# Waits ahead of the GpSimd scatters and the expert-block loads: a small GpSimd multiply before each group of indirect DMAs, and the xT wait moved from the sync queue to the vector engine's meta stage

A Trainium2 kernel in raw Bass, reviewed for correctness before it was run.

## The reference

~~~python
import numpy as np
import jax
import jax.numpy as jnp
def _softmax(x, axis=-1):
    return jax.nn.softmax(x, axis=axis)
def _gelu(x):
    return jax.nn.gelu(x, approximate=True)
def _silu(x):
    return jax.nn.silu(x)
def _sigmoid(x):
    return jax.nn.sigmoid(x)
def _layernorm(x, axis=-1, eps=1e-05):
    m = jnp.mean(x, axis=axis, keepdims=True)
    v = jnp.var(x, axis=axis, keepdims=True)
    return (x - m) / jnp.sqrt(v + eps)
def _scatter_add(tgt, idx, src, axis=0):
    return tgt.at[idx].add(src)
def _segment_sum(src, seg, n):
    return jax.ops.segment_sum(src, seg, n)
kernel_name = 'mk_conv_attn_hybrid_d2_conv_nhwc512_r4_dab20a'
def setup_inputs(seed: int=0):
    np.random.seed(seed)
    _w = jnp.asarray
    def _rec_inputs():
        import jax
        import jax.numpy as jnp
        _gk = jax.random.key(seed)
        x = -0.000125 + 0.9999 * jax.random.normal(jax.random.fold_in(_gk, 1), (32, 16, 32, 128), jnp.float32)
        return x
    x = _rec_inputs()
    def _L0_conv_setup():
        import jax, jax.numpy as jnp
        import numpy as np
        EMB = 128
        HEADS = 8
        N_AGENTS = 16
        SAMPLES = 5
        B, T = (32, 32)
        NEG = -1000000000.0
        key = jax.random.key(seed)
        ks = jax.random.split(key, 12)
        s = 1.0 / np.sqrt(EMB)
        inp = {'x': jax.random.normal(ks[0], (B, N_AGENTS, T, EMB), jnp.float32), 'coalition': jax.random.permutation(ks[1], N_AGENTS).astype(jnp.int32), 'masks': jax.random.randint(ks[2], (SAMPLES, N_AGENTS, N_AGENTS), 0, 2, jnp.int32), 'agent_temporal_mask': jnp.ones((B, T), jnp.int32), 'emb_W': jax.random.normal(ks[3], (N_AGENTS, EMB), jnp.float32), 'Wq': jax.random.uniform(ks[4], (EMB, EMB), jnp.float32, -s, s), 'bq': jnp.zeros((EMB,), jnp.float32), 'Wk': jax.random.uniform(ks[5], (EMB, EMB), jnp.float32, -s, s), 'bk': jnp.zeros((EMB,), jnp.float32), 'Wv': jax.random.uniform(ks[6], (EMB, EMB), jnp.float32, -s, s), 'bv': jnp.zeros((EMB,), jnp.float32), 'Wo': jax.random.uniform(ks[7], (EMB, EMB), jnp.float32, -s, s), 'bo': jnp.zeros((EMB,), jnp.float32)}
        return inp
    _L0_conv_all = _L0_conv_setup()
    _L0_conv_in = {k: v for k, v in _L0_conv_all.items() if k in ('coalition', 'masks', 'agent_temporal_mask', 'emb_W', 'Wq', 'bq', 'Wk', 'bk', 'Wv', 'bv', 'Wo', 'bo')}
    del _L0_conv_all
    def _L1_attn_setup():
        import jax, jax.numpy as jnp
        import numpy as np
        EPS = 1e-06
        H = 8
        def _feature_map(t):
            return jax.nn.elu(t) + 1.0
        key = jax.random.key(seed)
        ks = jax.random.split(key, 4)
        B, L, C = (4, 4096, 128)
        scale = 1.0 / np.sqrt(C)
        x = jax.random.normal(ks[0], (B, L, C), dtype=jnp.float32)
        Wq = jax.random.normal(ks[1], (C, C), dtype=jnp.float32) * scale
        Wk = jax.random.normal(ks[2], (C, C), dtype=jnp.float32) * scale
        Wv = jax.random.normal(ks[3], (C, C), dtype=jnp.float32) * scale
        bq = jnp.zeros((C,), dtype=jnp.float32)
        bk = jnp.zeros((C,), dtype=jnp.float32)
        bv = jnp.zeros((C,), dtype=jnp.float32)
        return {'x': x, 'Wq': Wq, 'bq': bq, 'Wk': Wk, 'bk': bk, 'Wv': Wv, 'bv': bv}
    _L1_attn_all = _L1_attn_setup()
    _L1_attn_in = {k: v for k, v in _L1_attn_all.items() if k in ('Wq', 'bq', 'Wk', 'bk', 'Wv', 'bv')}
    del _L1_attn_all
    def _L1_ffn_setup():
        import jax, jax.numpy as jnp
        import numpy as np
        TOP_K = 2
        def quick_gelu(x):
            return x * jax.nn.sigmoid(1.702 * x)
        key = jax.random.key(seed)
        ks = jax.random.split(key, 6)
        B, S, H, I, E = (8, 1024, 128, 256, 8)
        s_h = 1.0 / np.sqrt(H).astype(np.float32)
        s_i = 1.0 / np.sqrt(I).astype(np.float32)
        return {'hidden_states': jax.random.normal(ks[0], (B, S, H), jnp.float32), 'router_w': jax.random.normal(ks[1], (H, E), jnp.float32) * s_h, 'router_b': jnp.zeros((E,), jnp.float32), 'gate_up_proj': jax.random.normal(ks[2], (E, H, 2 * I), jnp.float32) * s_h, 'gate_up_proj_bias': jnp.zeros((E, 2 * I), jnp.float32), 'down_proj': jax.random.normal(ks[3], (E, I, H), jnp.float32) * s_i, 'down_proj_bias': jnp.zeros((E, H), jnp.float32)}
    _L1_ffn_all = _L1_ffn_setup()
    _L1_ffn_in = {k: v for k, v in _L1_ffn_all.items() if k in ('router_w', 'router_b', 'gate_up_proj', 'gate_up_proj_bias', 'down_proj', 'down_proj_bias')}
    del _L1_ffn_all
    return {'x': x, 'L0_conv_coalition': _L0_conv_in['coalition'], 'L0_conv_masks': _L0_conv_in['masks'], 'L0_conv_agent_temporal_mask': _L0_conv_in['agent_temporal_mask'], 'L0_conv_emb_W': _L0_conv_in['emb_W'], 'L0_conv_Wq': _L0_conv_in['Wq'], 'L0_conv_bq': _L0_conv_in['bq'], 'L0_conv_Wk': _L0_conv_in['Wk'], 'L0_conv_bk': _L0_conv_in['bk'], 'L0_conv_Wv': _L0_conv_in['Wv'], 'L0_conv_bv': _L0_conv_in['bv'], 'L0_conv_Wo': _L0_conv_in['Wo'], 'L0_conv_bo': _L0_conv_in['bo'], 'L1_attn_Wq': _L1_attn_in['Wq'], 'L1_attn_bq': _L1_attn_in['bq'], 'L1_attn_Wk': _L1_attn_in['Wk'], 'L1_attn_bk': _L1_attn_in['bk'], 'L1_attn_Wv': _L1_attn_in['Wv'], 'L1_attn_bv': _L1_attn_in['bv'], 'L1_ffn_router_w': _L1_ffn_in['router_w'], 'L1_ffn_router_b': _L1_ffn_in['router_b'], 'L1_ffn_gate_up_proj': _L1_ffn_in['gate_up_proj'], 'L1_ffn_gate_up_proj_bias': _L1_ffn_in['gate_up_proj_bias'], 'L1_ffn_down_proj': _L1_ffn_in['down_proj'], 'L1_ffn_down_proj_bias': _L1_ffn_in['down_proj_bias']}
def reference(x, L0_conv_coalition, L0_conv_masks, L0_conv_agent_temporal_mask, L0_conv_emb_W, L0_conv_Wq, L0_conv_bq, L0_conv_Wk, L0_conv_bk, L0_conv_Wv, L0_conv_bv, L0_conv_Wo, L0_conv_bo, L1_attn_Wq, L1_attn_bq, L1_attn_Wk, L1_attn_bk, L1_attn_Wv, L1_attn_bv, L1_ffn_router_w, L1_ffn_router_b, L1_ffn_gate_up_proj, L1_ffn_gate_up_proj_bias, L1_ffn_down_proj, L1_ffn_down_proj_bias):
    import jax
    import jax.numpy as jnp
    def _L0_conv_ref(x, coalition, masks, agent_temporal_mask, emb_W, Wq, bq, Wk, bk, Wv, bv, Wo, bo):
        import jax, jax.numpy as jnp
        import numpy as np
        EMB = 128
        HEADS = 8
        N_AGENTS = 16
        SAMPLES = 5
        B, T = (32, 32)
        NEG = -1000000000.0
        b, n_a, t, e = x.shape
        hd = e // HEADS
        xi = jnp.transpose(x, (0, 2, 1, 3)).reshape(b * t, n_a, e)
        xi = xi + emb_W[coalition][None, :, :]
        def proj(W, bias):
            y = jnp.einsum('bae,ef->baf', xi, W) + bias
            return y.reshape(b * t, n_a, HEADS, hd).transpose(0, 2, 1, 3)
        q, k, v = (proj(Wq, bq), proj(Wk, bk), proj(Wv, bv))
        scores = jnp.einsum('bhqd,bhkd->bhqk', q, k) / jnp.sqrt(jnp.float32(hd))
        eye = jnp.eye(n_a, dtype=jnp.float32)
        m = masks.astype(jnp.float32) * (1.0 - eye) + eye
        masked = jnp.where(m[:, None, None, :, :] > 0, scores[None], NEG)
        attn = jax.nn.softmax(masked, axis=-1)
        out_h = jnp.einsum('sbhqk,bhkd->bhqd', attn, v) / SAMPLES
        out = out_h.transpose(0, 2, 1, 3).reshape(b * t, n_a, e)
        out = jnp.einsum('bae,ef->baf', out, Wo) + bo
        return out.reshape(b, t, n_a, e).transpose(0, 2, 1, 3)
    def _L1_attn_ref(x, Wq, bq, Wk, bk, Wv, bv):
        import jax, jax.numpy as jnp
        import numpy as np
        EPS = 1e-06
        H = 8
        def _feature_map(t):
            return jax.nn.elu(t) + 1.0
        B, L, C = x.shape
        D = C // H
        q = (x @ Wq + bq).reshape(B, L, H, D)
        k = (x @ Wk + bk).reshape(B, L, H, D)
        v = (x @ Wv + bv).reshape(B, L, H, D)
        Q = _feature_map(q)
        K = _feature_map(k)
        S = v.shape[1]
        v_scaled = v / S
        KV = jnp.einsum('nshd,nshv->nhdv', K, v_scaled)
        Z = 1.0 / (jnp.einsum('nlhd,nhd->nlh', Q, K.sum(axis=1)) + EPS)
        out = jnp.einsum('nlhd,nhdv,nlh->nlhv', Q, KV, Z) * S
        return out.reshape(B, L, C)
    def _L1_ffn_ref(hidden_states, router_w, router_b, gate_up_proj, gate_up_proj_bias, down_proj, down_proj_bias):
        import jax, jax.numpy as jnp
        import numpy as np
        TOP_K = 2
        def quick_gelu(x):
            return x * jax.nn.sigmoid(1.702 * x)
        B, S, H = hidden_states.shape
        E = router_b.shape[0]
        x = hidden_states.reshape(-1, H)
        T = x.shape[0]
        logits = x @ router_w + router_b
        top_w, sel = jax.lax.top_k(logits, TOP_K)
        top_w = jax.nn.softmax(top_w, axis=-1)
        tok_w = jnp.zeros((T, E), x.dtype).at[jnp.arange(T)[:, None], sel].add(top_w)
        def body(acc, params):
            Wgu, bgu, Wd, bd, w_e = params
            gu = x @ Wgu + bgu
            gate, up = jnp.split(gu, 2, axis=-1)
            act = (up + 1.0) * quick_gelu(gate)
            out = act @ Wd + bd
            return (acc + out * w_e[:, None], None)
        acc0 = jnp.zeros((T, H), x.dtype)
        acc, _ = jax.lax.scan(body, acc0, (gate_up_proj, gate_up_proj_bias, down_proj, down_proj_bias, tok_w.T))
        return acc.reshape(B, S, H)
    def _gn(v, G=32, eps=1e-05):
        B_, H_, W_, C_ = v.shape
        g = v.reshape(B_, H_, W_, G, C_ // G)
        m = jnp.mean(g, axis=(1, 2, 4), keepdims=True)
        s = jnp.var(g, axis=(1, 2, 4), keepdims=True)
        return ((g - m) / jnp.sqrt(s + eps)).reshape(v.shape)
    def _ln_c(v, eps=1e-06):
        m = jnp.mean(v, axis=-1, keepdims=True)
        s = jnp.var(v, axis=-1, keepdims=True)
        return (v - m) / jnp.sqrt(s + eps)
    def _ln_t(v, eps=1e-05):
        m = jnp.mean(v, axis=-1, keepdims=True)
        s = jnp.var(v, axis=-1, keepdims=True)
        return (v - m) / jnp.sqrt(s + eps)
    def _to_tokens(v):
        B_, H_, W_, C_ = v.shape
        return v.reshape(B_, H_ * W_, C_)
    def _from_tokens(t, like):
        return t.reshape(like.shape)
    x = x + _L0_conv_ref(_gn(x), L0_conv_coalition, L0_conv_masks, L0_conv_agent_temporal_mask, L0_conv_emb_W, L0_conv_Wq, L0_conv_bq, L0_conv_Wk, L0_conv_bk, L0_conv_Wv, L0_conv_bv, L0_conv_Wo, L0_conv_bo)
    t = _to_tokens(x)
    t = t + _L1_attn_ref(_ln_t(t), L1_attn_Wq, L1_attn_bq, L1_attn_Wk, L1_attn_bk, L1_attn_Wv, L1_attn_bv)
    t = t + _L1_ffn_ref(_ln_t(t), L1_ffn_router_w, L1_ffn_router_b, L1_ffn_gate_up_proj, L1_ffn_gate_up_proj_bias, L1_ffn_down_proj, L1_ffn_down_proj_bias)
    x = _from_tokens(t, x)
    return x
_drawn_inputs = setup_inputs
def setup_inputs(seed=0):
    import zlib
    import numpy as np
    out = dict(_drawn_inputs(seed))
    spreads = {'L0_conv_bq': (0.0, 0.1),
     'L0_conv_bk': (0.0, 0.8),
     'L0_conv_bv': (0.0, 0.1),
     'L0_conv_bo': (0.0, 0.1),
     'L1_attn_bq': (0.0, 0.509),
     'L1_attn_bk': (0.0, 0.672),
     'L1_attn_bv': (0.0, 0.1),
     'L1_ffn_router_b': (0.0, 0.1),
     'L1_ffn_gate_up_proj_bias': (0.0, 0.1),
     'L1_ffn_down_proj_bias': (0.0, 0.1)}
    factors = {}
    for name, (base, spread) in spreads.items():
        noise = np.random.default_rng([zlib.crc32(name.encode()), seed]).standard_normal(out[name].shape)
        drawn = base * np.exp(spread * noise) if base else spread * noise
        out[name] = jnp.asarray(drawn.astype(out[name].dtype))
    for name, factor in factors.items():
        out[name] = (out[name] * factor).astype(out[name].dtype)
    return out
~~~

## The kernel before

This version passed the check below.

Parts that the change does not touch are left out, as marked.

~~~python
from contextlib import ExitStack
from types import SimpleNamespace
import numpy as np
import concourse.bass as bass
from concourse import mybir
F32, F16, I32 = mybir.dt.float32, mybir.dt.float16, mybir.dt.int32
ALU = mybir.AluOpType
ACT = mybir.ActivationFunctionType
AX = mybir.AxisListType
P = 128
B, A, T, C = 32, 16, 32, 128
H, HD = 8, 16
S = 5
TILES = A * T // P
TOK = A * T
PAIRS = B // 2
WS = 64.0
GN_EPS, LN_EPS, ATT_EPS = 1e-5, 1e-5, 1e-6
TABLE_STEP = 18
E, I = 8, 256
BLOCK = 256
REGION = B * TOK + BLOCK
BLOCKS = 2 * B * TOK // BLOCK + E
ROW = C + 4
LN_STEPS, ROUTE_STEPS, PLACE_STEPS = 7, 22, 15
NO_SLOT = 1e6
SP_ = 64
CONST = {}
def _constants():
# ... lines 30 to 40 left out
    put(0, "eye_qk", np.tile(np.eye(A), (S, 1)))
# ... lines 42 to 44 left out
    put(1, "rank_of", np.tile(float(E) - np.arange(E), (P, 8)))
    put(1, "region", np.tile(np.arange(E) * float(REGION), (P, 8)))
    put(1, "block_no", np.tile(np.arange(BLOCKS) * 1.0, (P, 1)))
# ... lines 48 to 50 left out
EARLY, LATE = _constants()
# ... lines 52 to 73 left out
def agent_attention(nc, cst, resid, ones16, x, coalition, masks, emb_W, Wq, bq, Wk, bk, Wv, bv, Wo, bo, consts):
    with ExitStack() as ctx:
        def sb(name, shape, dt=F32):
            return ctx.enter_context(nc.sbuf_tensor(name, shape, dt))
        def sem(name):
            return ctx.enter_context(nc.semaphore(name))
# ... lines 80 to 107 left out
        gtmp = carve([P, 2, B])
        half = carve([P, B])
        rstd = sb("rstd", [P, B])
        nmr = carve([P, B])
# ... lines 112 to 133 left out
        ps = ctx.enter_context(nc.psum_tensor("ps", [P, 8, TOK], F32))
        bank_xy, bank_q, bank_k, bank_vo, bank_s, bank_t, bank_d = (ps[:, n, :] for n in range(7))
        s = SimpleNamespace(**{n: sem(n) for n in """
            consts_in weights_in masks_in coal_in emb_in resid_in gx0_in gx1_in gx2_in gx3_in x0_in x1_in
            setup_v spread_done half_set setup_pe gT_psum gst_done gvar_done gsum_done gmean_psum rstd_done shift_done
            xT_psum xi_done xh_done xl_done q_psum k_psum v_psum q32_done qh_done ql_done k32_done kh_done
            kl_done v32_done vh_done vl_done bdq_done s_psum rmax_done sm_done e_done et_psum et_done d_psum
            recip_done w_psum p_done ph_done pl_done bdp_done o_psum o32_done ot_psum ot32_done oth_done
            otl_done y_psum x1_done out_done""".split()})
        gx_in, x_in = [s.gx0_in, s.gx1_in, s.gx2_in, s.gx3_in], [s.x0_in, s.x1_in]
        block = ctx.enter_context(nc.Block())
        @block.sync
        def _(sp):
# ... lines 147 to 168 left out
            with sp.Fori(1, PAIRS) as m:
                second_pass(m)
        @block.gpsimd
        def _(pool):
            g = nc.gpsimd
            g.memset(half[:], -0.5).then_inc(s.half_set, 1)
            pool.wait_ge(s.coal_in, 16)
            g.indirect_dma_start(emb16[:], None, emb_W, bass.IndirectOffsetOnAxis(ap=coal[:], axis=0)).then_inc(s.emb_in, 16)
            pool.wait_ge(s.half_set, 1)
            pool.wait_ge(s.gvar_done, 1)
            g.tensor_tensor(rstd[:], gtmp[:, 1, :], half[:], ALU.pow).then_inc(s.rstd_done, 1)
            def low(dst, full, high, full_done, high_done, done, n, free, freed):
                need(pool, full_done, n + 1)
                need(pool, high_done, n + 1)
                need(pool, free, freed)
                g.tensor_tensor(dst, full, high, ALU.subtract).then_inc(done, 1)
            def xl(b, u):
# ... lines 186 to 196 left out
            def body(m, on):
# ... lines 198 to 212 left out
                if on(3):
                    otl(e + 1, 1)
            pipelined(pool, PAIRS, 4, body)
        @block.scalar
        def _(act):
# ... lines 218 to 301 left out
        def _(pe):
# ... lines 303 to 327 left out
            pe.wait_ge(s.spread_done, 1)
            def xT(b, u):
                need(pe, x_in[u], 16 * (b // 2 + 1) if isinstance(b, int) else 8 * (b - u + 2))
                need(pe, s.xi_done, b)
# ... lines 332 to 423 left out
            def body(m, on):
                b, c, d, e = 2 * m, 2 * m - 2, 2 * m - 4, 2 * m - 6
                if on(0):
                    xT(b, 0)
                if on(1):
                    qk(c, 0)
                if on(0):
                    xT(b + 1, 1)
                if on(2):
                    weights(m - 2)
# ... lines 434 to 460 left out
        def _(dve):
# ... lines 462 to 488 left out
            step(v.tensor_scalar(brow[:], brow[:], WS, None, ALU.mult))
            row = brow[:].rearrange("p (o c) -> p o c", o=1).to_broadcast([1, TILES, C])
            hi, lo = (bo_hl[r:r + 1, :].rearrange("p (o c) -> p o c", o=TILES) for r in (0, 32))
            step(v.tensor_copy(hi, row))
            step(v.tensor_copy(lo, row))
            step(v.tensor_tensor(brow[:], brow[:], bo_hl[0:1, 0:C], ALU.subtract))
            step(v.tensor_copy(lo, row))
            with dve.Fori(0, B // 4) as m:
                for u in range(4):
# ... lines 498 to 523 left out
            def xi_(b, u):
# ... lines 525 to 527 left out
                v.scalar_tensor_tensor(xi[:, u, :].rearrange("p (t a) -> p t a", a=A), bank_xy.rearrange("p (a t) -> p t a", a=A),
                                       rstd[:, bass.ds(b, 1)],
                                       shift[:, bass.ds(b, 1), :].to_broadcast([P, T, A]), ALU.mult, ALU.add).then_inc(s.xi_done, 1)
            def shifted(c, u):
                need(dve, s.s_psum, c + 1)
# ... lines 533 to 569 left out
                if on(2):
                    spread(bdp[:, 1], phl[:, 1], [(s.ph_done, d + 2), (s.pl_done, d + 2)], s.o_psum, d, s.bdp_done)
                if on(1):
                    need(dve, s.d_psum, m)
                    need(dve, s.w_psum, m - 1)
                    v.reciprocal(recip[:].rearrange("p n g -> p (n g)"), bank_d).then_inc(s.recip_done, 1)
                if on(0):
                    spread(bdq[:, 0], qhl[:, 0], [(s.qh_done, b + 1), (s.ql_done, b + 1)], s.s_psum, b - 1, s.bdq_done)
                if on(3):
                    if isinstance(m, int) and m == 3:
                        pass
                    add(e, 0)
                if on(0):
                    spread(bdq[:, 1], qhl[:, 1], [(s.qh_done, b + 2), (s.ql_done, b + 2)], s.s_psum, b, s.bdq_done)
                if on(3):
                    add(e + 1, 1)
            dve.wait_ge(s.resid_in, 16 * B)
            pipelined(dve, PAIRS, 4, body)
def chain(eng, sem, base):
    done = [0]
    def step(ins, wait=True):
        ins.then_inc(sem, 1)
        done[0] += 1
        if wait:
            eng.wait_ge(sem, base + done[0])
    return step
def token_mixer(nc, cst, resid, ones16, ident, late, ffn, rows_dram, Wq, bq, Wk, bk, Wv, bv, router_w, router_b,
                gate_up, gate_up_bias, down, down_bias):
    rank_of = const(cst, "rank_of")
    w1_hl, b1_hl, w2_hl, b2_hl = ffn["w1_hl"], ffn["b1_hl"], ffn["w2_hl"], ffn["b2_hl"]
    with ExitStack() as ctx:
        def sb(name, shape, dt=F32):
            return ctx.enter_context(nc.sbuf_tensor(name, shape, dt))
        wq = sb("m_wq", [P, C])
        wkv = sb("m_wkv", [P, 2, C])
        wr = sb("m_wr", [P, E])
        bq_col = sb("m_bq", [P, 1])
        bkv_f = sb("m_bkv_f", [1, 2, C])
        bkv_t = sb("m_bkv_t", [1, 2, C])
        bkv_hl = sb("m_bkv_hl", [64, 2, 2 * C], F16)
        rb = sb("m_rb", [P, E])
        w1_f = sb("m_w1_f", [P, E, 2 * I])
        w2_f = sb("m_w2_f", [P, E, 2, C])
        b1_f = sb("m_b1_f", [1, E * 2 * I])
        b2_f = sb("m_b2_f", [1, E * C])
        before16 = sb("m_before16", [P, P], F16)
        half = sb("m_half", [P, 8])
        st6 = sb("m_st6", [P, 2, 8, 6])
        stw = sb("m_stw", [P, 2, 6, 8])
        xn = sb("m_xn", [P, 2, TOK])
        xt = sb("m_xt", [P, 2, TOK])
        ef = sb("m_ef", [P, 2, TOK])
        rf = sb("m_rf", [P, 2, TOK])
        qf = sb("m_qf", [P, 2, TOK])
        kf = sb("m_kf", [P, 2, TOK])
        vo = sb("m_vo", [P, 2, TILES, C + 2])
        kv = sb("m_kv", [P, 2, C + H])
        den = sb("m_den", [P, 2, TILES, H])
        mix = sb("m_mix", [P, TOK])
        xn2 = sb("m_xn2", [P, 2, TOK])
        xt2 = sb("m_xt2", [P, 2, TOK])
        rows = sb("m_rows", [P, 4, TILES, ROW])
        place = sb("m_place", [P, 4, TILES, 2], I32)
        lg = sb("m_lg", [P, 8, E])
        oh = sb("m_oh", [P, 2, 8, E])
        tmp = sb("m_tmp", [P, 2, 8, E])
        best = sb("m_best", [P, 8, 8])
        oh16 = sb("m_oh16", [P, 8, E], F16)
        ahead16 = sb("m_ahead16", [P, 9, E], F16)
        spot = sb("m_spot", [P, 8, E])
        ps = ctx.enter_context(nc.psum_tensor("m_ps", [P, 8, TOK], F32))
        bank_x, bank_q, banks_kv, bank_s, banks_o, bank_r = ps[:, 0], ps[:, 1], ps[:, 2:4], ps[:, 4], ps[:, 5:7], ps[:, 7]
        s = SimpleNamespace(**{n: ctx.enter_context(nc.semaphore("m_" + n)) for n in """
            small_in w1_in w2_in b_in set_v set_a set_g kv_bias w1f_done w1h_done
            stat1 stat2 pow1 pow2 norm1 xT xt_done q_psum kv_psum qe_done ke_done v_done qf_done kf_done
            s_psum kv_done o_psum mix_step add_done norm2 hi_done lo_done xT2 xt2_done lg_psum route ew_done
            rank_psum place_step place_done rows_out table late_in""".split()})
        block = ctx.enter_context(nc.Block())
        @block.sync
        def _(sp):
            sp.dma_start(cst[:], late).then_inc(s.late_in, 16)
            sp.dma_start(wq[:], Wq).then_inc(s.small_in, 16)
            sp.dma_start(wkv[:, 0, :], Wk).then_inc(s.small_in, 16)
            sp.dma_start(wkv[:, 1, :], Wv).then_inc(s.small_in, 16)
            sp.dma_start(wr[:], router_w).then_inc(s.small_in, 16)
            sp.dma_start(bq_col[:], bq.rearrange("(c o) -> c o", o=1)).then_inc(s.small_in, 16)
            sp.dma_start(bkv_f[:, 0, :], bk.rearrange("(o c) -> o c", o=1)).then_inc(s.small_in, 16)
            sp.dma_start(bkv_f[:, 1, :], bv.rearrange("(o c) -> o c", o=1)).then_inc(s.small_in, 16)
            sp.dma_start(rb[:], router_b.rearrange("(o e) -> o e", o=1).to_broadcast([P, E])).then_inc(s.small_in, 16)
            sp.dma_start(w1_f[:], gate_up.rearrange("e c i -> c e i")).then_inc(s.w1_in, 16)
            sp.dma_start(w2_f[:], down.rearrange("e (n i) c -> i e n c", n=2)).then_inc(s.w2_in, 16)
            sp.dma_start(b1_f[:], gate_up_bias.rearrange("(o e) i -> o (e i)", o=1)).then_inc(s.b_in, 16)
            sp.dma_start(b2_f[:], down_bias.rearrange("(o e) c -> o (e c)", o=1)).then_inc(s.b_in, 16)
        @block.gpsimd
        def _(pool):
            g = nc.gpsimd
            g.memset(half[:], -0.5).then_inc(s.set_g, 1)
            pool.wait_ge(s.set_g, 1)
            def power(n, k, stat, steps, norm, pow_done):
                pool.wait_ge(stat, steps * (k + 1))
                need(pool, norm, 2 * k)
                g.tensor_tensor(stw[:, n, 5, :], stw[:, n, 4, :], half[:], ALU.pow).then_inc(pow_done, 1)
            def send(slot, u, k):
                if u == 0:
                    pool.wait_ge(s.place_done, k + 1)
                    pool.wait_ge(s.lo_done, 2 * k + 2)
                    need(pool, s.rows_out, 16 * 16 * k)
                for j in range(TILES):
                    for n in range(2):
                        g.indirect_dma_start(rows_dram, bass.IndirectOffsetOnAxis(ap=place[:, slot, j, n:n + 1], axis=0),
                                             rows[:, slot, j, :], None).then_inc(s.rows_out, 16)
            def body(m, odd, on):
                if on(0):
                    power(0, m, s.stat1, LN_STEPS, s.norm1, s.pow1)
                if on(5):
                    send(2 * (1 - odd), 0, m - 5)
                if on(3):
                    power(1, m - 3, s.stat2, LN_STEPS, s.norm2, s.pow2)
                if on(5):
                    send(2 * (1 - odd) + 1, 1, m - 5)
            pipelined_by_two(pool, PAIRS, 6, body)
            pool.wait_ge(s.rows_out, 16 * 16 * PAIRS)
        @block.scalar
        def _(act):
            a = nc.scalar
            act.wait_ge(s.small_in, 16 * 8)
            act.wait_ge(s.w1_in, 16)
            a.activation(w1_f[:], w1_f[:], ACT.Copy, scale=2 * WS).then_inc(s.w1f_done, 1)
            act.wait_ge(s.w2_in, 16)
            a.activation(w2_f[:], w2_f[:], ACT.Copy, scale=WS).then_inc(s.w1f_done, 1)
            act.wait_ge(s.w1f_done, 2)
            a.activation(w1_hl[:, :, 0, :], w1_f[:], ACT.Copy).then_inc(s.w1h_done, 1)
            a.activation(w2_hl[:, :, 0], w2_f[:], ACT.Copy).then_inc(s.w1h_done, 1)
            def xt_(b, u):
                need(act, s.xT, b + 1)
                need(act, s.kv_psum, b - 1)
                a.activation(xt[:, u, :], bank_x, ACT.Copy).then_inc(s.xt_done, 1)
            def q(b, u):
                need(act, s.q_psum, b + 1)
                need(act, s.qf_done, b)
                a.activation(ef[:, 0, :], bank_q, ACT.Exp, bias=bq_col[:]).then_inc(s.qe_done, 1)
                a.activation(rf[:, 0, :], bank_q, ACT.Relu, bias=bq_col[:]).then_inc(s.qe_done, 1)
            def k_v(b, u):
                need(act, s.kv_psum, b + 1)
                need(act, s.kf_done, b)
                kv4 = banks_kv.rearrange("p n (i w c) -> p (n i) w c", i=2, w=2)
                a.activation(ef[:, 1, :].rearrange("p (j c) -> p j c", j=TILES), kv4[:, :, 0, :], ACT.Exp).then_inc(s.ke_done, 1)
                a.activation(rf[:, 1, :].rearrange("p (j c) -> p j c", j=TILES), kv4[:, :, 0, :], ACT.Relu).then_inc(s.ke_done, 1)
                need(act, s.s_psum, b - 1)
                a.activation(vo[:, u, :, 0:C], kv4[:, :, 1, :], ACT.Copy).then_inc(s.v_done, 1)
            def xt2_(d, u):
                need(act, s.xT2, d + 1)
                need(act, s.lg_psum, d - 1)
                a.activation(xt2[:, u, :], bank_r, ACT.Copy).then_inc(s.xt2_done, 1)
            def hi(d, u, k, slot):
# ... lines 725 to 751 left out
        def _(pe):
            t = nc.tensor
            pe.wait_ge(s.set_v, 11)
            def xT(b, u, m):
                need(pe, s.norm1, b + 1)
                need(pe, s.xt_done, b)
                if u == 0:
                    need(pe, s.place_done, m - 4)
                for j in range(TILES):
                    last = t.transpose(bank_x[:, j * P:(j + 1) * P], xn[:, u, j * P:(j + 1) * P], ident)
                last.then_inc(s.xT, 1)
            def q(b, u):
                need(pe, s.xt_done, b + 1)
                need(pe, s.qe_done, 2 * b)
                t.matmul(bank_q, wq[:], xt[:, u, :], start=True, stop=True).then_inc(s.q_psum, 1)
# ... lines 767 to 796 left out
            def logits(d, u, k, b_next):
                need(pe, s.xt2_done, d + 1)
                need(pe, s.place_done, k)
                if b_next is not None:
                    need(pe, s.xt_done, b_next)
                for j in range(TILES):
                    n = (u * TILES + j) * E
# ... lines 804 to 810 left out
            def body(m, odd, on):
                b, c, d = 2 * m - 2, 2 * m - 4, 2 * m - 8
                for u in range(2):
                    if on(1):
                        xT(b + u, u, m)
                    if on(2):
                        sums(c + u, u)
# ... lines 818 to 835 left out
        def _(dve):
            v = nc.vector
            dve.wait_ge(s.small_in, 16 * 8)
            dve.wait_ge(s.late_in, 16)
            step = chain(dve, s.set_v, 0)
            step(v.tensor_scalar(wq[:], wq[:], 2.0, None, ALU.mult), False)
            step(v.tensor_scalar(wkv[:], wkv[:], 2.0, None, ALU.mult), False)
# ... lines 843 to 847 left out
            step(v.tensor_copy(before16[:], const(cst, "before")))
            row = bkv_f[:].rearrange("p w c -> p (w c)")
            both = row.rearrange("p (o c) -> p o c", o=1).to_broadcast([1, 2, 2 * C])
            step(v.tensor_copy(bkv_hl[0:1], both))
            tmp_row = bkv_t[:].rearrange("p w c -> p (w c)")
            step(v.tensor_tensor(tmp_row, row, bkv_hl[0:1, 0, :], ALU.subtract))
            step(v.tensor_copy(bkv_hl[32:33], tmp_row.rearrange("p (o c) -> p o c", o=1).to_broadcast([1, 2, 2 * C])))
            step(v.memset(b1_hl[:], 0.0), False)
# ... lines 856 to 939 left out
            def placed(k, d, slot):
# ... lines 941 to 951 left out
                ids = const(cst, "slot1").rearrange("p (b j) -> p b j", j=TILES)
                step(v.tensor_copy(word(3), ids[:, bass.ds(d, 2), :]), False)
                need(dve, s.rank_psum, k + 1)
                region = const(cst, "region").rearrange("p (n e) -> p n e", e=E)
# ... lines 956 to 964 left out
            def body(m, odd, on):
                b, c, d = 2 * m - 2, 2 * m - 4, 2 * m - 8
                if on(1):
                    norm(0, b, 0, m - 1, xn, s.pow1, [(s.xT, b - 1)], s.norm1)
                    norm(0, b + 1, 1, m - 1, xn, s.pow1, [(s.xT, b)], s.norm1)
                if on(4):
                    for u in range(2):
# ... lines 972 to 997 left out
            step = chain(dve, s.table, 0)
            cnt, cnti, nb, delta, cum = (ffn[n] for n in ("cnt", "cnti", "nb", "delta", "cum"))
            step(v.tensor_copy(cnt[:], bank_s[:, 0:E]))
            step(v.tensor_tensor(ffn["tail_i"][:], cnt[:], const(cst, "region")[:, 0:E], ALU.add), False)
            step(v.tensor_scalar(cnti[:], cnt[:], float(BLOCK - 1), None, ALU.add))
            step(v.tensor_scalar(cnti[:], cnti[:], BLOCK.bit_length() - 1, None, ALU.arith_shift_right))
            step(v.tensor_copy(nb[:], cnti[:]))
            step(v.tensor_scalar(delta[:], nb[:], -float(BLOCK), float(REGION), ALU.mult, ALU.add))
            step(v.tensor_copy(cum[:], nb[:]))
            for e in range(1, E):
                step(v.tensor_tensor(cum[:, e:e + 1], cum[:, e - 1:e], nb[:, e:e + 1], ALU.add))
            expert, first, over = ffn["expert"], ffn["first"], ffn["over"]
            number = const(cst, "block_no")
            step(v.memset(expert[:], float(E)), False)
            step(v.tensor_scalar(first[:], number, float(BLOCK), None, ALU.mult))
            for e in range(E):
                step(v.tensor_scalar(over[:], number, cum[:, e:e + 1], None, ALU.is_ge))
                step(v.tensor_tensor(expert[:], expert[:], over[:], ALU.subtract), False)
                step(v.scalar_tensor_tensor(first[:], over[:], delta[:, e:e + 1], first[:], ALU.mult, ALU.add))
            step(v.tensor_scalar(expert[:], expert[:], 1.0, None, ALU.max), False)
            step(v.tensor_scalar(first[:], first[:], float(E * REGION), None, ALU.min))
            step(v.tensor_scalar(ffn["expert_i"][:], expert[:], -1.0, float(E), ALU.mult, ALU.add), False)
            step(v.tensor_copy(ffn["first_i"][:], first[:]))
            step(v.memset(ffn["nobody"][:], 0.0))
            step(v.memset(ffn["nobody"][:, :, C + 3:C + 4], NO_SLOT))
META_STEPS = 4
def in_turns(eng, *stages):
    def turn(m, exists):
        for p in range(4):
            for lag, f in stages:
                if exists(4 * m + p - lag):
                    f(4 * m + p - lag, (p - lag) % 4)
    turn(0, lambda k: k >= 0)
    with eng.Fori(1, BLOCKS // 4) as m:
        turn(m, lambda k: True)
    turn(BLOCKS // 4, lambda k: k < BLOCKS)
def experts(nc, ident, ffn, rows_dram, res_dram):
    w1_hl, b1_hl, w2_hl, b2_hl = ffn["w1_hl"], ffn["b1_hl"], ffn["w2_hl"], ffn["b2_hl"]
    with ExitStack() as ctx:
        def sb(name, shape, dt=F32):
            return ctx.enter_context(nc.sbuf_tensor(name, shape, dt))
        ident16 = sb("e_ident16", [P, P], F16)
        ones16 = sb("e_ones16", [P, BLOCK], F16)
        xg = sb("e_xg", [P, 4, 2, ROW])
        xt = sb("e_xt", [P, 2, 2, BLOCK], F16)
        sig = sb("e_sig", [P, 2, 2 * BLOCK])
        gs = sb("e_gs", [P, 2, 2 * BLOCK])
        hid = sb("e_hid", [P, 2, 2 * BLOCK])
        hid_hl = sb("e_hid_hl", [P, 2, 2, 2, BLOCK], F16)
        first_choice = sb("e_first", [P, 2, 2])
        wt = sb("e_wt", [P, 4, 2])
        dest = sb("e_dest", [P, 4, 2], I32)
        y = sb("e_y", [P, 4, 2, C])
        ps = ctx.enter_context(nc.psum_tensor("e_ps", [P, 8, 2 * BLOCK], F32))
        s = SimpleNamespace(**{n: ctx.enter_context(nc.semaphore("e_" + n)) for n in """
            set_v nobody_in x0_in x1_in x2_in x3_in xT xt_done g_psum u_psum sig_done gs_done hid_done hh_done
            hl_done y_psum y_done meta r0_out r1_out r2_out r3_out""".split()})
        x_in = [s.x0_in, s.x1_in, s.x2_in, s.x3_in]
        r_out = [s.r0_out, s.r1_out, s.r2_out, s.r3_out]
        quads = BLOCKS // 4
        block = ctx.enter_context(nc.Block())
        @block.sync
        def _(sp):
            nobody = ffn["nobody"]
            fill = lambda row: rows_dram[row].rearrange("(n p) w -> p n w", p=P)
            sp.dma_start(rows_dram[E * REGION:E * REGION + BLOCK].rearrange("(n p) w -> p n w", p=P), nobody[:]).then_inc(s.nobody_in, 16)
            for e in range(E):
                row = sp.value_load(ffn["tail_i"][0:1, e:e + 1], min_val=e * REGION, max_val=(e + 1) * REGION - BLOCK)
                sp.dma_start(rows_dram[bass.ds(row, BLOCK)].rearrange("(n p) w -> p n w", p=P), nobody[:]).then_inc(s.nobody_in, 16)
            sp.wait_ge(s.nobody_in, 16 * (E + 1))
            def load(m):
                for i in range(4):
                    need(sp, s.xT, 4 * m + i - 3)
                    need(sp, s.meta, META_STEPS * (4 * m + i - 3))
                    row = sp.value_load(ffn["first_i"][0:1, bass.ds(4 * m + i, 1)], min_val=0, max_val=E * REGION)
                    sp.dma_start(xg[:, i], rows_dram[bass.ds(row, BLOCK)].rearrange("(n p) w -> p n w", p=P)).then_inc(x_in[i], 16)
            load(0)
            with sp.Fori(1, quads) as m:
                load(m)
        @block.gpsimd
        def _(pool):
            def send(m):
                for i in range(4):
                    pool.wait_ge(s.y_done, 4 * m + i + 1)
                    for n in range(2):
                        nc.gpsimd.indirect_dma_start(res_dram, bass.IndirectOffsetOnAxis(ap=dest[:, i, n:n + 1], axis=0),
                                                     y[:, i, n, :], None, bounds_check=2 * B * TOK - 1, oob_is_err=False).then_inc(r_out[i], 16)
            with pool.Fori(0, quads) as m:
                send(m)
            for r in r_out:
                pool.wait_ge(r, 16 * 2 * quads)
        @block.tensor
        def _(pe):
            t = nc.tensor
            pe.wait_ge(s.set_v, 2)
            def expert(k):
                return pe.value_load(ffn["expert_i"][0:1, bass.ds(k, 1)], min_val=0, max_val=E - 1)
            def xT(k, i):
                pe.wait_ge(x_in[i], 4 * (k - i) + 16)
                need(pe, s.xt_done, k - 1)
                dst = ps[:, i % 2, 0:BLOCK].bitcast(F16).rearrange("p (l n c) -> p l n c", l=2, n=2)
                src = xg[:, i].bitcast(F16)
                for l in range(2):
                    for n in range(2):
                        last = t.transpose(dst[:, l, n], src[:, n, l * C:(l + 1) * C], ident16[:])
                last.then_inc(s.xT, 1)
            def inner(k, i):
                e = expert(k)
                need(pe, s.xt_done, k + 1)
                x2 = [xt[:, i % 2, l, :] for l in range(2)]
                for bank, part, free, psum in ((2, 0, s.gs_done, s.g_psum), (4, 2, s.hid_done, s.u_psum)):
                    need(pe, free, k - 1)
                    for n in range(2):
                        at = (part + n) * P
                        o = ps[:, bank + i % 2, n * BLOCK:(n + 1) * BLOCK]
                        hi, lo = (w1_hl[:, bass.ds(e, 1), l, at:at + P].rearrange("p o c -> p (o c)") for l in range(2))
                        t.matmul(o, b1_hl[:, bass.ds(e, 1), at:at + P].rearrange("p o c -> p (o c)"), ones16[:], start=True, stop=False)
                        t.matmul(o, hi, x2[0], start=False, stop=False)
                        t.matmul(o, hi, x2[1], start=False, stop=False)
                        last = t.matmul(o, lo, x2[0], start=False, stop=True)
                    last.then_inc(psum, 1)
            def outer(k, i):
                e = expert(k)
                need(pe, s.hl_done, k + 1)
                need(pe, s.y_done, k - 1)
                for n in range(2):
                    o = ps[:, 6 + i % 2, n * C:(n + 1) * C]
                    t.matmul(o, ones16[:, 0:P], b2_hl[:, bass.ds(e, 1), :].rearrange("p o c -> p (o c)"), start=True, stop=False)
                    for q in range(2):
                        hi, lo = (hid_hl[:, i % 2, l, q, n * P:(n + 1) * P] for l in range(2))
                        whi, wlo = (w2_hl[:, bass.ds(e, 1), l, q, :].rearrange("p o c -> p (o c)") for l in range(2))
                        t.matmul(o, hi, whi, start=False, stop=False)
                        t.matmul(o, hi, wlo, start=False, stop=False)
                        last = t.matmul(o, lo, whi, start=False, stop=q == 1)
                last.then_inc(s.y_psum, 1)
            in_turns(pe, (0, xT), (1, inner), (3, outer))
        @block.scalar
        def _(act):
            a = nc.scalar
            def x(k, i):
                need(act, s.xT, k + 1)
                need(act, s.u_psum, k - 1)
                a.activation(xt[:, i % 2].rearrange("p l c -> p (l c)"), ps[:, i % 2, 0:BLOCK].bitcast(F16), ACT.Copy).then_inc(s.xt_done, 1)
            def sigmoid(k, i):
                need(act, s.g_psum, k + 1)
                need(act, s.gs_done, k - 1)
                a.activation(sig[:, i % 2], ps[:, 2 + i % 2], ACT.Sigmoid, scale=1.702 / WS).then_inc(s.sig_done, 1)
            def high(k, i):
                need(act, s.hid_done, k + 1)
                need(act, s.y_psum, k - 1)
                need(act, s.hl_done, k - 1)
                a.activation(hid_hl[:, i % 2, 0].rearrange("p q c -> p (q c)"), hid[:, i % 2], ACT.Copy).then_inc(s.hh_done, 1)
            def result(k, i):
                need(act, s.y_psum, k + 1)
                need(act, s.meta, META_STEPS * (k + 1))
                need(act, r_out[i], 8 * (k - i))
                for n in range(2):
                    ins = a.activation(y[:, i, n, :], ps[:, 6 + i % 2, n * C:(n + 1) * C], ACT.Copy, scale=wt[:, i, n:n + 1])
                ins.then_inc(s.y_done, 1)
            in_turns(act, (0, x), (1, sigmoid), (1, high), (3, result))
        @block.vector
        def _(dve):
            v = nc.vector
            step = chain(dve, s.set_v, 0)
            step(v.tensor_copy(ident16[:], ident))
            step(v.memset(ones16[:], 1.0))
            def meta(k, i):
                need(dve, x_in[i], 4 * (k - i) + 16)
                need(dve, s.y_done, k - 3)
                need(dve, r_out[i], 8 * (k - i))
                step = chain(dve, s.meta, META_STEPS * k)
                word = lambda n: xg[:, i, :, C + n]
                one = first_choice[:, i % 2]
                step(v.tensor_scalar(one, word(2), ffn["expert"][:, bass.ds(k, 1)], None, ALU.is_equal))
                step(v.tensor_tensor(wt[:, i], one, word(1), ALU.mult), False)
                step(v.tensor_tensor(dest[:, i], word(3), one, ALU.subtract))
                step(v.tensor_tensor(wt[:, i], wt[:, i], word(0), ALU.add), False)
            def gated(k, i):
                need(dve, s.sig_done, k + 1)
                need(dve, s.hid_done, k - 1)
                v.scalar_tensor_tensor(gs[:, i % 2], ps[:, 2 + i % 2], 1.0 / (WS * WS), sig[:, i % 2], ALU.mult, ALU.mult).then_inc(s.gs_done, 1)
                need(dve, s.gs_done, k + 1)
                need(dve, s.u_psum, k + 1)
                need(dve, s.hl_done, k - 1)
                need(dve, s.hh_done, k - 1)
                v.scalar_tensor_tensor(hid[:, i % 2], ps[:, 4 + i % 2], WS, gs[:, i % 2], ALU.add, ALU.mult).then_inc(s.hid_done, 1)
            def low(k, i):
                need(dve, s.hh_done, k + 1)
                need(dve, s.y_psum, k - 1)
                v.tensor_tensor(hid_hl[:, i % 2, 1].rearrange("p q c -> p (q c)"), hid[:, i % 2],
                                hid_hl[:, i % 2, 0].rearrange("p q c -> p (q c)"), ALU.subtract).then_inc(s.hl_done, 1)
            in_turns(dve, (1, meta), (1, gated), (2, low))
def combine(nc, resid, res_dram, out):
    out_tok = out.rearrange("b a (tl j) c -> b (a tl) (j c)", j=TILES)
    res_tok = res_dram.rearrange("(b p j n) c -> b p (j n c)", p=P, j=TILES, n=2)
    with ExitStack() as ctx:
        yb = ctx.enter_context(nc.sbuf_tensor("c_y", [P, 4, 2 * TOK], F32))
        s = SimpleNamespace(**{n: ctx.enter_context(nc.semaphore("c_" + n)) for n in
                               "y0_in y1_in y2_in y3_in one_done both_done out_done".split()})
        y_in = [s.y0_in, s.y1_in, s.y2_in, s.y3_in]
        block = ctx.enter_context(nc.Block())
        @block.sync
        def _(sp):
            def load(m):
                for i in range(4):
                    need(sp, s.both_done, 4 * m + i - 3)
                    sp.dma_start(yb[:, i, :], res_tok[4 * m + i]).then_inc(y_in[i], 16)
            load(0)
            with sp.Fori(1, B // 4) as m:
                load(m)
        @block.vector
        def _(dve):
            with dve.Fori(0, B // 4) as m:
                for i in range(4):
                    b = 4 * m + i
                    y4 = yb[:, i, :].rearrange("p (j n c) -> p j n c", j=TILES, n=2)
# ... lines 1214 to 1224 left out
def build(nc, t):
    rows_dram = nc.dram_tensor("rows", (E * REGION + BLOCK, ROW), F32, kind="Internal").ap()
    res_dram = nc.dram_tensor("results", (2 * B * TOK, C), F32, kind="Internal").ap()
    with ExitStack() as ctx:
        def sb(name, shape, dt=F32):
            return ctx.enter_context(nc.sbuf_tensor(name, shape, dt))
# ... lines 1231 to 1235 left out
        late = sb("late", [P, LATE.shape[1]])
        ffn = {
            "w1_hl": sb("w1_hl", [P, E, 2, 2 * I], F16), "b1_hl": sb("b1_hl", [P, E, 2 * I], F16),
            "w2_hl": sb("w2_hl", [P, E, 2, 2, C], F16), "b2_hl": sb("b2_hl", [P, E, C], F16),
            "cnt": sb("cnt", [P, E]), "cnti": sb("cnti", [P, E], I32), "nb": sb("nb", [P, E]),
            "delta": sb("delta", [P, E]), "cum": sb("cum", [P, E]), "tail_i": sb("tail_i", [P, E], I32),
            "expert": sb("expert", [P, BLOCKS]), "first": sb("first", [P, BLOCKS]), "over": sb("over", [P, BLOCKS]),
            "expert_i": sb("expert_i", [P, BLOCKS], I32), "first_i": sb("first_i", [P, BLOCKS], I32),
            "nobody": sb("nobody", [P, 2, ROW]),
        }
        ident = const(early, "ident")
        token_mixer(nc, late, resid, ones16, ident, t["late"], ffn, rows_dram, *(t["L1_attn_" + n] for n in "Wq bq Wk bk Wv bv".split()),
                    *(t["L1_ffn_" + n] for n in "router_w router_b gate_up_proj gate_up_proj_bias down_proj down_proj_bias".split()))
        experts(nc, ident, ffn, rows_dram, res_dram)
        combine(nc, resid, res_dram, t["out"])
_INS = """x L0_conv_coalition L0_conv_masks L0_conv_emb_W L0_conv_Wq L0_conv_bq L0_conv_Wk L0_conv_bk L0_conv_Wv L0_conv_bv
    L0_conv_Wo L0_conv_bo L1_attn_Wq L1_attn_bq L1_attn_Wk L1_attn_bk L1_attn_Wv L1_attn_bv L1_ffn_router_w L1_ffn_router_b
    L1_ffn_gate_up_proj L1_ffn_gate_up_proj_bias L1_ffn_down_proj L1_ffn_down_proj_bias""".split()
def kernel(**inputs):
# ... lines 1255 to 1258 left out
    for name, a in [(n, inputs[n]) for n in _INS] + [("early", EARLY), ("late", LATE)]:
        a = np.ascontiguousarray(a)
        arrays[f"in_{name}"] = a
        tensors[name] = nc.dram_tensor(f"in_{name}", a.shape, mybir.dt.from_np(a.dtype), kind="ExternalInput").ap()
    tensors["out"] = nc.dram_tensor("out_0", (B, A, T, C), F32, kind="ExternalOutput").ap()
# ... lines 1264 to 1266 left out
~~~

## The change

The change alters what stands between the waits that guard the DMAs and the DMAs themselves. On GpSimd, a one-element multiply into a scratch cell now stands between the waits and the indirect scatters, so an engine instruction holds the queue until the rows or results are ready. On the sync queue, the block's start row is loaded into a register before the wait, and one wait on `meta` guards the refill of `xg`. The vector engine's `meta` takes over the wait on `xT`, so its completion also vouches for the transposes.

~~~diff
--- before.py
+++ after.py
@@ -613,8 +613,9 @@
         b1_f = sb("m_b1_f", [1, E * 2 * I])
         b2_f = sb("m_b2_f", [1, E * C])
         before16 = sb("m_before16", [P, P], F16)
         half = sb("m_half", [P, 8])
+        held = sb("m_held", [1, 1])
         st6 = sb("m_st6", [P, 2, 8, 6])
         stw = sb("m_stw", [P, 2, 6, 8])
         xn = sb("m_xn", [P, 2, TOK])
         xt = sb("m_xt", [P, 2, TOK])
@@ -664,8 +665,10 @@
         def _(pool):
             g = nc.gpsimd
             g.memset(half[:], -0.5).then_inc(s.set_g, 1)
             pool.wait_ge(s.set_g, 1)
+            def hold(one):
+                g.tensor_tensor(held[:], one, one, ALU.mult)
             def power(n, k, stat, steps, norm, pow_done):
                 pool.wait_ge(stat, steps * (k + 1))
                 need(pool, norm, 2 * k)
                 g.tensor_tensor(stw[:, n, 5, :], stw[:, n, 4, :], half[:], ALU.pow).then_inc(pow_done, 1)
@@ -673,8 +676,9 @@
                 if u == 0:
                     pool.wait_ge(s.place_done, k + 1)
                     pool.wait_ge(s.lo_done, 2 * k + 2)
                     need(pool, s.rows_out, 16 * 16 * k)
+                    hold(half[0:1, 0:1])
                 for j in range(TILES):
                     for n in range(2):
                         g.indirect_dma_start(rows_dram, bass.IndirectOffsetOnAxis(ap=place[:, slot, j, n:n + 1], axis=0),
                                              rows[:, slot, j, :], None).then_inc(s.rows_out, 16)
@@ -1047,11 +1051,12 @@
         first_choice = sb("e_first", [P, 2, 2])
         wt = sb("e_wt", [P, 4, 2])
         dest = sb("e_dest", [P, 4, 2], I32)
         y = sb("e_y", [P, 4, 2, C])
+        one, held = sb("e_one", [1, 1]), sb("e_held", [1, 1])
         ps = ctx.enter_context(nc.psum_tensor("e_ps", [P, 8, 2 * BLOCK], F32))
         s = SimpleNamespace(**{n: ctx.enter_context(nc.semaphore("e_" + n)) for n in """
-            set_v nobody_in x0_in x1_in x2_in x3_in xT xt_done g_psum u_psum sig_done gs_done hid_done hh_done
+            set_v set_g nobody_in x0_in x1_in x2_in x3_in xT xt_done g_psum u_psum sig_done gs_done hid_done hh_done
             hl_done y_psum y_done meta r0_out r1_out r2_out r3_out""".split()})
         x_in = [s.x0_in, s.x1_in, s.x2_in, s.x3_in]
         r_out = [s.r0_out, s.r1_out, s.r2_out, s.r3_out]
         quads = BLOCKS // 4
@@ -1066,20 +1071,22 @@
                 sp.dma_start(rows_dram[bass.ds(row, BLOCK)].rearrange("(n p) w -> p n w", p=P), nobody[:]).then_inc(s.nobody_in, 16)
             sp.wait_ge(s.nobody_in, 16 * (E + 1))
             def load(m):
                 for i in range(4):
-                    need(sp, s.xT, 4 * m + i - 3)
+                    row = sp.value_load(ffn["first_i"][0:1, bass.ds(4 * m + i, 1)], min_val=0, max_val=E * REGION)
                     need(sp, s.meta, META_STEPS * (4 * m + i - 3))
-                    row = sp.value_load(ffn["first_i"][0:1, bass.ds(4 * m + i, 1)], min_val=0, max_val=E * REGION)
                     sp.dma_start(xg[:, i], rows_dram[bass.ds(row, BLOCK)].rearrange("(n p) w -> p n w", p=P)).then_inc(x_in[i], 16)
             load(0)
             with sp.Fori(1, quads) as m:
                 load(m)
         @block.gpsimd
         def _(pool):
+            nc.gpsimd.memset(one[:], 0.0).then_inc(s.set_g, 1)
+            pool.wait_ge(s.set_g, 1)
             def send(m):
                 for i in range(4):
                     pool.wait_ge(s.y_done, 4 * m + i + 1)
+                    nc.gpsimd.tensor_tensor(held[:], one[:], one[:], ALU.mult)
                     for n in range(2):
                         nc.gpsimd.indirect_dma_start(res_dram, bass.IndirectOffsetOnAxis(ap=dest[:, i, n:n + 1], axis=0),
                                                      y[:, i, n, :], None, bounds_check=2 * B * TOK - 1, oob_is_err=False).then_inc(r_out[i], 16)
             with pool.Fori(0, quads) as m:
@@ -1162,8 +1169,9 @@
             step(v.tensor_copy(ident16[:], ident))
             step(v.memset(ones16[:], 1.0))
             def meta(k, i):
                 need(dve, x_in[i], 4 * (k - i) + 16)
+                need(dve, s.xT, k + 1)
                 need(dve, s.y_done, k - 3)
                 need(dve, r_out[i], 8 * (k - i))
                 step = chain(dve, s.meta, META_STEPS * k)
                 word = lambda n: xg[:, i, :, C + n]
~~~

## The check

The check is the build for the chip, then a run in the instruction-level simulator with its race detector on. The run must end, and the outputs must be finite and agree with the reference within bounds. The ways it can end:

A. it passes
B. a data race: two accesses to the same memory (SBUF, PSUM or DRAM) that nothing orders, a PSUM bank conflict among them
C. a semaphore race: a wait that different increments can meet, or an increment or clear that is not ordered with a wait and can change what the wait sees
D. deadlock or hang: instructions wait on each other for ever, whether the build finds the cycle, the simulator stops, or the run times out
E. NaN or inf turns up in an output or on the way
F. wrong values: finite, but they differ from the reference by more than the check allows
G. a read of memory that was never written or still holds another tile's data, or an access out of bounds
H. the build refuses the kernel: no space, an operand or instruction that the hardware rules do not allow, or a check of the builder such as low-precision accumulation
I. the chip stops the program with an error

## The review, before the run

**Refill of `xg` (SP), the only ordering removed.** Slot i is written by the load of block k = 4m+i. It is read by PE `xT(k)` and by the four DVE steps of `meta(k)`.

- Before, SP waited for `xT` >= k-3 and `meta` >= 4(k-3). Now only `need(sp, s.meta, META_STEPS * (4 * m + i - 3))` remains.
- `meta(k)` now starts with `need(dve, s.xT, k + 1)`. All four increments of `meta(k-4)` therefore come after the PE increment number k-3, which sits on the last transpose of block k-4.
- For k = 4, SP waits for `meta` >= 4. `meta(0)` waits for `xT` >= 1. Both readers have finished before the refill.
- The same chain puts PE's and DVE's waits on `x_in[i]` before the next increment of that semaphore. `xT` has only PE as incrementer, and `meta` only DVE.

**Deadlock.** DVE runs `meta(t-1)` in turn t, and it needs `xT(t-1)`, the first PE item of turn t-1.
- PE reaches it after `inner(t-3)` and `outer(t-5)`. These need `gated(t-5)` and `low(t-5)`, from DVE turns t-4 and t-3.
- `xT(t-1)` needs `xt_done` for block t-3. ACT's `x(t-3)` needs `u_psum` of block t-5. Its load needs `meta(t-5)` from DVE turn t-4.
- Every edge named here goes to an earlier turn. Prologue and tail use the same function; `need(act, s.xT, k + 1)` already has this form.

**`value_load` before the wait.** `first_i` is finished by DVE in the preceding block and is not written in `experts`. The register only has to survive one wait. Bounds are unchanged.

**New GpSimd operands.**
- `half` is set and `set_g` waited for before any `hold`.
- `one` in `experts` gets a memset, an increment and `pool.wait_ge(s.set_g, 1)` before it is read. `set_g` was added to the semaphore list.
- The name `one` inside `meta` is a local and does not rebind the [1,1] tensor.
- `tensor_tensor` with both inputs the same [1,1] fp32 cell in SBUF is an ordinary GpSimd instruction. The values are 0.25 and 0, and nothing reads them.

**Waits ahead of the scatters.** `place_done`, `lo_done`, `rows_out` and `y_done` are still waited for on the same queue before the first indirect DMA. The multiply adds no increment, so the totals 16·16 per pair and 32 per quad on each `r_out[i]` stay right.

**Space.** The listed `token_mixer` tensors come to about 99 KiB per partition. `ffn` is about 38 KiB and `resid` presumably 64 KiB; the two constant blocks and `ones16` add a few KiB. That is near the roughly 208 KiB usable that the Trainium skill's SBUF page gives. The earlier version fitted, and one more 4-byte cell is unlikely to cross the limit.

**Least trusted place: `held`.** `g.tensor_tensor(held[:], one, one, ALU.mult)` has no `then_inc`. Successive multiplies write the same four bytes: 16 in the mixer (one per pair) and 136 in `experts`.
- No semaphore separates two of them, so this is a same-engine write after write.
- All of them touch partition 0, which one Q7 core serves. The Trainium skill's GPSIMD page warns of a read of partitions that a different core wrote, which is not the case here.
- The passing kernel issues runs of `t.matmul(o, ...)` into one PSUM region with no semaphore between them, so program order counts at least for PE writes.
- Against that, `gated` waits on DVE's own `hid_done` before reusing `gs`. This hints that same-engine reuse may be checked strictly.
- A detector that demands a completion between any two overlapping writes would report `held`. One that accepts in-order writes of one engine would not.

**Numerics.** No computed value changes.

Chances: A 0.57, B 0.32, C 0.02, D 0.02, E 0.005, F 0.01, G 0.015, H 0.03, I 0.01.

Forecast: A.

## The result

The version failed with a data race.

~~~text
RaceCondition: Single-core race (core 0)
WRITE(m_held) without proper synchronization with prior op WRITE(m_held) which is Pool instruction #400, but this WRITE is only synchronized with Pool instructions through #390.
Prior Instruction I-5221 :  PL TensorTensor wait:S[m_rows_out]>=R[Pool_tmp_5218] out=[dt.float32@m_held_set:[[1, 1], [1, 1]]] in=[dt.float32@m_half_set:[[8, 1], [1, 1]], dt.float32@m_half_set:[[8, 1], [1, 1]]] op=AluOpType.mult 
Current Instruction I-5284 :  PL TensorTensor wait:S[m_rows_out]>=2816 out=[dt.float32@m_held_set:[[1, 1], [1, 1]]] in=[dt.float32@m_half_set:[[8, 1], [1, 1]], dt.float32@m_half_set:[[8, 1], [1, 1]]] op=AluOpType.mult 
~~~

## The repair

A later version passed the same check. Against the failing version:

~~~diff
--- before.py
+++ after.py
@@ -608,19 +608,18 @@
         bkv_t = sb("m_bkv_t", [1, 2, C])
         bkv_hl = sb("m_bkv_hl", [64, 2, 2 * C], F16)
         rb = sb("m_rb", [P, E])
         w1_f = sb("m_w1_f", [P, E, 2 * I])
         w2_f = sb("m_w2_f", [P, E, 2, C])
         b1_f = sb("m_b1_f", [1, E * 2 * I])
         b2_f = sb("m_b2_f", [1, E * C])
         before16 = sb("m_before16", [P, P], F16)
         half = sb("m_half", [P, 8])
-        held = sb("m_held", [1, 1])
         st6 = sb("m_st6", [P, 2, 8, 6])
         stw = sb("m_stw", [P, 2, 6, 8])
         xn = sb("m_xn", [P, 2, TOK])
         xt = sb("m_xt", [P, 2, TOK])
         ef = sb("m_ef", [P, 2, TOK])
         rf = sb("m_rf", [P, 2, TOK])
         qf = sb("m_qf", [P, 2, TOK])
         kf = sb("m_kf", [P, 2, TOK])
         vo = sb("m_vo", [P, 2, TILES, C + 2])
@@ -660,43 +659,41 @@
             sp.dma_start(w1_f[:], gate_up.rearrange("e c i -> c e i")).then_inc(s.w1_in, 16)
             sp.dma_start(w2_f[:], down.rearrange("e (n i) c -> i e n c", n=2)).then_inc(s.w2_in, 16)
             sp.dma_start(b1_f[:], gate_up_bias.rearrange("(o e) i -> o (e i)", o=1)).then_inc(s.b_in, 16)
             sp.dma_start(b2_f[:], down_bias.rearrange("(o e) c -> o (e c)", o=1)).then_inc(s.b_in, 16)
         @block.gpsimd
         def _(pool):
             g = nc.gpsimd
             g.memset(half[:], -0.5).then_inc(s.set_g, 1)
             pool.wait_ge(s.set_g, 1)
-            def hold(one):
-                g.tensor_tensor(held[:], one, one, ALU.mult)
             def power(n, k, stat, steps, norm, pow_done):
                 pool.wait_ge(stat, steps * (k + 1))
                 need(pool, norm, 2 * k)
                 g.tensor_tensor(stw[:, n, 5, :], stw[:, n, 4, :], half[:], ALU.pow).then_inc(pow_done, 1)
-            def send(slot, u, k):
-                if u == 0:
-                    pool.wait_ge(s.place_done, k + 1)
-                    pool.wait_ge(s.lo_done, 2 * k + 2)
-                    need(pool, s.rows_out, 16 * 16 * k)
-                    hold(half[0:1, 0:1])
+            def rows_ready(k):
+                pool.wait_ge(s.place_done, k + 1)
+                pool.wait_ge(s.lo_done, 2 * k + 2)
+                need(pool, s.rows_out, 16 * 16 * k)
+            def send(slot):
                 for j in range(TILES):
                     for n in range(2):
                         g.indirect_dma_start(rows_dram, bass.IndirectOffsetOnAxis(ap=place[:, slot, j, n:n + 1], axis=0),
                                              rows[:, slot, j, :], None).then_inc(s.rows_out, 16)
             def body(m, odd, on):
                 if on(0):
                     power(0, m, s.stat1, LN_STEPS, s.norm1, s.pow1)
                 if on(5):
-                    send(2 * (1 - odd), 0, m - 5)
+                    rows_ready(m - 5)
                 if on(3):
                     power(1, m - 3, s.stat2, LN_STEPS, s.norm2, s.pow2)
                 if on(5):
-                    send(2 * (1 - odd) + 1, 1, m - 5)
+                    send(2 * (1 - odd))
+                    send(2 * (1 - odd) + 1)
             pipelined_by_two(pool, PAIRS, 6, body)
             pool.wait_ge(s.rows_out, 16 * 16 * PAIRS)
         @block.scalar
         def _(act):
             a = nc.scalar
             act.wait_ge(s.small_in, 16 * 8)
             act.wait_ge(s.w1_in, 16)
             a.activation(w1_f[:], w1_f[:], ACT.Copy, scale=2 * WS).then_inc(s.w1f_done, 1)
             act.wait_ge(s.w2_in, 16)
@@ -1049,19 +1046,19 @@
         hid = sb("e_hid", [P, 2, 2 * BLOCK])
         hid_hl = sb("e_hid_hl", [P, 2, 2, 2, BLOCK], F16)
         first_choice = sb("e_first", [P, 2, 2])
         wt = sb("e_wt", [P, 4, 2])
         dest = sb("e_dest", [P, 4, 2], I32)
         y = sb("e_y", [P, 4, 2, C])
         one, held = sb("e_one", [1, 1]), sb("e_held", [1, 1])
         ps = ctx.enter_context(nc.psum_tensor("e_ps", [P, 8, 2 * BLOCK], F32))
         s = SimpleNamespace(**{n: ctx.enter_context(nc.semaphore("e_" + n)) for n in """
-            set_v set_g nobody_in x0_in x1_in x2_in x3_in xT xt_done g_psum u_psum sig_done gs_done hid_done hh_done
+            set_v set_g held nobody_in x0_in x1_in x2_in x3_in xT xt_done g_psum u_psum sig_done gs_done hid_done hh_done
             hl_done y_psum y_done meta r0_out r1_out r2_out r3_out""".split()})
         x_in = [s.x0_in, s.x1_in, s.x2_in, s.x3_in]
         r_out = [s.r0_out, s.r1_out, s.r2_out, s.r3_out]
         quads = BLOCKS // 4
         block = ctx.enter_context(nc.Block())
         @block.sync
         def _(sp):
             nobody = ffn["nobody"]
             fill = lambda row: rows_dram[row].rearrange("(n p) w -> p n w", p=P)
@@ -1078,24 +1075,26 @@
             load(0)
             with sp.Fori(1, quads) as m:
                 load(m)
         @block.gpsimd
         def _(pool):
             nc.gpsimd.memset(one[:], 0.0).then_inc(s.set_g, 1)
             pool.wait_ge(s.set_g, 1)
             def send(m):
                 for i in range(4):
+                    need(pool, s.held, 4 * m + i)
                     pool.wait_ge(s.y_done, 4 * m + i + 1)
-                    nc.gpsimd.tensor_tensor(held[:], one[:], one[:], ALU.mult)
+                    nc.gpsimd.tensor_tensor(held[:], one[:], one[:], ALU.mult).then_inc(s.held, 1)
                     for n in range(2):
                         nc.gpsimd.indirect_dma_start(res_dram, bass.IndirectOffsetOnAxis(ap=dest[:, i, n:n + 1], axis=0),
                                                      y[:, i, n, :], None, bounds_check=2 * B * TOK - 1, oob_is_err=False).then_inc(r_out[i], 16)
-            with pool.Fori(0, quads) as m:
+            send(0)
+            with pool.Fori(1, quads) as m:
                 send(m)
             for r in r_out:
                 pool.wait_ge(r, 16 * 2 * quads)
         @block.tensor
         def _(pe):
             t = nc.tensor
             pe.wait_ge(s.set_v, 2)
             def expert(k):
                 return pe.value_load(ffn["expert_i"][0:1, bass.ds(k, 1)], min_val=0, max_val=E - 1)
~~~

## Which parts matter

Each of these was run through the same check:

- only the part of the repair at lines 1058 to 1058 (from `set_v set_g nobody_in x0_in x1_in x2_in x3_in xT xt_done g_psum u_psum`) of the failing version: failed with a data race, as before
- the repair without its part at lines 617 to 617 (from `held = sb("m_held", [1, 1])`) of the failing version: passed the check
- the repair without its part at lines 669 to 670 (from `def hold(one):`) of the failing version: passed the check
- the repair without its part at lines 1087 to 1092 (from `pool.wait_ge(s.y_done, 4 * m + i + 1)`) of the failing version: failed with a data race ("RaceCondition: Single-core race (core 0) / WRITE(e_held) without proper synchronization with prior op WRITE(e_held) which is Pool instruction #491, but this WRITE is only synchronized with Pool instructions through #490. / Prior Instruction I-9242 :  PL TensorTensor wait:S[e_y_done]>=R[Pool_tmp_9239] out=[dt.float32@e_held_set:[[1, 1], [1, 1]]] in=[dt.float32@e_one_set:[[1, 1], [1, 1]], dt.float32@e_one_set:[[1, 1], [1, 1]]] op=AluOpType.mult ")

## Why

**The fault.** Two GpSimd multiplies write one cell again and again and signal nothing. In the mixer it is `g.tensor_tensor(held[:], one, one, ALU.mult)`, called once per pair. In `experts` it is `nc.gpsimd.tensor_tensor(held[:], one[:], one[:], ALU.mult)`, issued once per block, 136 times. Neither has a `then_inc`, so no wait can observe its completion directly. The detector does not accept program order on the Pool queue as ordering for two writes of the same bytes.

**The message by count.** The current write waits for `m_rows_out` >= 2816 = 256 · 11, so it is the hold for k = 11 in trip m = 16. The prior write has a register bound, so it is in the loop.

Take each memset, multiply, power and indirect DMA as one Pool instruction. A full trip is then `power(0, …)`, the hold, 8 DMAs, `power(1, …)`, 8 DMAs. If #400 is the hold of trip 15 (k = 10), #399 is `power(0, 15)`, #391 to #398 are DMAs and #390 is `power(1, 11)` of trip 14.

That matches "only synchronized with Pool instructions through #390". The k = 11 hold waits for `lo_done` and `place_done` of pair 11. That pair's second norm uses the `pow2` that `power(1, 11)` signalled. Nothing later on Pool had been observed.

The wait on `rows_out` covers 176 DMAs, 16 of them queued behind #400. Their completion did not count as proof that #400 had finished.

**Why first at trip 16.** At m = 16 `on(0)` is off, so Pool no longer waits for `stat1`. In earlier trips that wait probably ordered the holds through the vector engine, after it had consumed the previous trip's `pow2`. The vector-engine lines that would settle this are left out.

**The second site.** With the repair's lines 1087 to 1092 withheld, the run failed on `e_held`, #491 against #490. Counting on with every hold removed (#400 and the ten before it among them), the mixer ends at #489. The memset of `one`, whose `set_g` is waited for, is then #490, and the first multiply is #491. The two messages agree. The site in `experts` would have failed by itself.

**What repairs it.**
- Mixer: the call `hold(half[0:1, 0:1])` goes, so no write of `m_held` remains. `rows_ready` keeps the waits ahead of `power(1, …)`, where they already stood, and the first send moves behind it, so that both sends follow it.
- `experts`: `.then_inc(s.held, 1)` with `need(pool, s.held, 4 * m + i)` makes each multiply wait until all earlier ones have completed. The declaration of `held` in the semaphore list is what these lines use. Adding that declaration alone failed as before.
- `send(0)` with `Fori(1, quads)` lies in the same tested part. Whether the peeling is needed is not settled, because `need` is left out.

These edits cure the reported races: one write is removed, the other is ordered by completion.

**What does not matter.** Keeping `held = sb("m_held", [1, 1])`, or keeping `def hold(one):`, still passed. The moves of the `xT` wait and of `value_load` are untouched by the repair and passed with it.

## On a chip

The code shows no harm to results: each multiply writes the same constant (0.25 or 0) and no line reads `held`. The cell is on one partition, and the Trainium skill's "GPSIMD Engine Reference" says one core serves that partition and starts the next instruction after finishing its share of the last. On that basis only the checker objects; no chip run is shown.

## The review in hindsight

The review found the right cell, `held`, called it the least trusted place and gave B 0.32, then forecast A. The weak step is: "The passing kernel issues runs of `t.matmul(o, ...)` into one PSUM region with no semaphore between them, so program order counts at least for PE writes." That concerns accumulation into PSUM and was allowed to weigh for plain SBUF writes on Pool without a check.

The code held nearer evidence. `gated` waits on the vector engine's own `hid_done` before it rewrites `gs`. `chain` waits after a step by default. On the scalar engine, `act.wait_ge(s.w1f_done, 2)` waits for that engine's own activations before reading what they wrote. The review cited only the first of these, as a hint.

"No semaphore separates two of them" was also not traced through other engines. The tool credited synchronisation through #390 and reported no earlier pair of holds, which suggests that indirect ordering existed and ran out at trip 16.

## What to carry to other kernels

When a change adds an instruction only for its effect on queue timing, treat its output as a buffer: check that each rewrite of a scratch cell is ordered after the completion of the one before, by a semaphore and a wait or by an explicit drain, even on one engine (matmuls on PE aside, unless they are from different row tiles of one tiling mode) and even if nobody reads it. The completion of DMAs queued behind an engine instruction did not count here as completion of that instruction. Check the trips where a pipeline stage drops out, since ordering borrowed from that stage's waits can go with it.
